# A change to a kernel

A Trainium2 kernel in Tile for eight cores. Each change is traced through the code before it is run; then its result is given, and at the end why.

## The inputs

From the reference program:

~~~python
kernel_name = 'mk_adaln_d1_jaxref_r4_572efa'
~~~

The reference program's inputs, by name, type and shape, before any split over the cores:

~~~text
L0_attn_x: bfloat16 [2, 2048, 256]
L0_attn_Wq: bfloat16 [256, 256]
L0_attn_bq: bfloat16 [256]
L0_attn_Wk: bfloat16 [256, 256]
L0_attn_bk: bfloat16 [256]
L0_attn_Wv: bfloat16 [256, 256]
L0_attn_bv: bfloat16 [256]
L0_attn_Wo: bfloat16 [256, 256]
L0_attn_bo: bfloat16 [256]
L0_ffn_w1: bfloat16 [8, 256, 128]
L0_ffn_b1: bfloat16 [8, 128]
L0_ffn_w2: bfloat16 [8, 128, 256]
L0_ffn_b2: bfloat16 [8, 256]
L0_ffn_centroids: bfloat16 [8, 256]
L0_ffn_w_route: bfloat16 [8, 256]
L0_c: bfloat16 [2, 256]
L0_wmod: bfloat16 [256, 1536]
~~~

## The kernel

This version passes the check below.

~~~python
from concourse import mybir, bass
from concourse.mybir import AxisListType, EngineType
from concourse.replica_groups import get_cc_xor_peer_info
F32 = mybir.dt.float32
BF = mybir.dt.bfloat16
A = mybir.AluOpType
ACT = mybir.ActivationFunctionType
def input_shard_spec():
    return {
        "L0_attn_x": ("core_a", ("core_b", "hbm"), None),
        "L0_c": ("core_a", None),
    }
def kernel(tc, ins, outs):
    nc = tc.nc
    V, S, P, T, SP = nc.vector, nc.scalar, nc.gpsimd, nc.tensor, nc.sync
    out = outs[0]
    groups = [list(range(8))]
    order = {EngineType.PE, EngineType.DVE, EngineType.Activation, EngineType.SP, EngineType.Pool}
    with (
        tc.sbuf_pool(name="k", bufs=1) as k,
        tc.sbuf_pool(name="w", bufs=2) as w,
        tc.psum_pool(name="ps", bufs=1) as ps,
    ):
        y = k.tile([128, 4, 256], BF, name="y")
        every = [k.tile([128, 8, 256], BF, name=f"every{t}") for t in range(4)]
        with tc.manual_schedule(engines=order):
            x = k.tile([128, 4, 256], BF, name="x")
            xv = ins["L0_attn_x"][0, :, :].rearrange("(p t) e -> p t e", t=4)
            rowc = k.tile([2, 128], BF, name="rowc")
            rows = k.tile([12, 128], BF, name="rows")
            wm = k.tile([128, 2, 1536], BF, name="wm")
            wmv = ins["L0_wmod"][:, :].rearrange("(k p) n -> p k n", p=128)
            wk = k.tile([128, 2, 256], BF, name="wk")
            wv = k.tile([128, 2, 256], BF, name="wv")
            wq = k.tile([128, 2, 256], BF, name="wq")
            wo = k.tile([128, 2, 256], BF, name="wo")
            brow = k.tile([128, 512], BF, name="brow")
            w1 = k.tile([128, 8, 2, 128], BF, name="w1")
            w2 = k.tile([128, 8, 256], BF, name="w2")
            b2 = k.tile([128, 256], BF, name="b2")
            cen = k.tile([8, 256], BF, name="cen")
            wr = k.tile([8, 256], BF, name="wr")
            def wnat(n):
                return ins[n][:, :].rearrange("(c p) i -> p c i", p=128)
            def halves(n):
                return ins[n][:].rearrange("(k p) -> k p", p=128)
            dma = SP.dma_start
            dum = k.tile([128, 512], BF, name="dum")
            V.memset(dum[:], 0.0)
            ones = k.tile([128, 128], BF, name="ones")
            pid = nc.vector.partition_id()
            r0 = nc.vector.snap((pid // 4) * 4)
            V.memset(ones[:], 1.0)
            V.memset(brow[:], 0.0)
            V.memset(b2[:], 0.0)
            gpad = k.tile([128, 4, 128], BF, name="gpad")
            V.memset(gpad[:], 0.0)
            sel = k.tile([128, 128], BF, name="sel")
            V.memset(sel[:], 0.0)
            V.memset(sel[0:1, :], 1.0)
            dma(out=x[:, 0:2, :], in_=xv[:, 0:2, :])
            dma(out=rowc[:], in_=ins["L0_c"][:, :].rearrange("b (k p) -> (b k) p", p=128))
            dma(out=x[:, 2:4, :], in_=xv[:, 2:4, :])
            dma(out=wk[:], in_=wnat("L0_attn_Wk"))
            dma(out=wv[:], in_=wnat("L0_attn_Wv"))
            dma(out=wm[:, :, 0:512], in_=wmv[:, :, 0:512])
            dma(out=brow[0:1, 0:256], in_=ins["L0_attn_bk"][:].unsqueeze(0))
            dma(out=brow[0:1, 256:512], in_=ins["L0_attn_bv"][:].unsqueeze(0))
            dma(out=wq[:], in_=wnat("L0_attn_Wq"))
            dma(out=rows[0:2, :], in_=halves("L0_attn_bq"))
            dma(out=rows[2:4, :], in_=halves("L0_attn_bo"))
            dma(out=rows[4:12, :], in_=ins["L0_ffn_b1"][:, :])
            dma(out=wm[:, :, 512:1536], in_=wmv[:, :, 512:1536])
            dma(out=wo[:], in_=wnat("L0_attn_Wo"))
            dma(out=cen[:], in_=ins["L0_ffn_centroids"][:, :])
            dma(out=wr[:], in_=ins["L0_ffn_w_route"][:, :])
            dma(out=w2[:], in_=ins["L0_ffn_w2"][:, :, :].rearrange("e h d -> h e d"))
            dma(out=b2[0:8, :], in_=ins["L0_ffn_b2"][:, :])
            dma(out=w1[:], in_=ins["L0_ffn_w1"][:, :, :].rearrange("e (p k) h -> p e k h", k=2))
            warm = k.tile([128, 1], F32, name="warm")
            S.activation(warm[:], ones[:, 0:1], ACT.Exp)
            ident = k.tile([128, 128], BF, name="ident")
            P.memset(ident[:], 0.0)
            P.affine_select(out=ident[:], in_=ident[:], compare_op=A.not_equal, fill=1.0, base=0,
                            pattern=[[-1, 128]], channel_multiplier=1)
            mhalf = k.tile([128, 4], F32, name="mhalf")
            P.memset(mhalf[:], -0.5)
            mask = k.tile([128, 8, 16], F32, name="mask")
            P.memset(mask[:], 1.0)
            P.affine_select(out=mask[:], in_=mask[:], compare_op=A.is_ge, fill=0.0, base=0,
                            pattern=[[-16, 8], [0, 16]], channel_multiplier=1)
            P.affine_select(out=mask[:], in_=mask[:], compare_op=A.is_ge, fill=0.0, base=15,
                            pattern=[[16, 8], [0, 16]], channel_multiplier=-1)
            kvp = ps.tile([128, 512], F32, tag="m", bufs=2, name="kvp")
            idle = [kvp, True]
            def dummies(n, cols=256):
                for _ in range(n):
                    c = 512 if idle[1] else cols
                    T.matmul(idle[0][:, 0:c], dum[:, 0:128], dum[:, 0:c], start=idle[1], stop=False, skip_group_check=True)
                    idle[1] = False
            dummies(4, 512)
            def ln_stats(src, nt, nm, before_aggr=None, between=None, before_eps=None):
                st = w.tile([128, nt, 6], F32, name="st" + nm)
                mv = w.tile([128, nt, 2], F32, name="mv" + nm)
                for i in range(nt):
                    if i == 1 and between:
                        between()
                    V.bn_stats(st[:, i, :], src[:, i, :])
                if before_aggr:
                    before_aggr()
                for i in range(nt):
                    V.bn_aggr(mv[:, i, :], st[:, i, :])
                if before_eps:
                    before_eps()
                ve = w.tile([128, nt], F32, name="ve" + nm)
                V.tensor_scalar(ve[:], mv[:, :, 1], 1e-5, None, op0=A.add)
                rs = w.tile([128, nt], F32, name="rs" + nm)
                P.tensor_tensor(rs[:], ve[:], mhalf[:, 0:nt], op=A.pow)
                return mv, rs
            def norm(dst, src, mv, rs, i):
                V.tensor_scalar(dst[:, i, :], src[:, i, :], mv[:, i, 0:1], rs[:, i:i + 1], op0=A.subtract, op1=A.mult)
            hT = k.tile([128, 2, 512], BF, name="hT")
            aff1 = k.tile([128, 4], F32, name="aff1")
            ln, xns, kvs_, ems = {}, {}, {}, {}
            def norm1(t):
                xns[t] = k.tile([128, 1, 256], BF, name=f"xn{t}")
                mv, rs = ln[t // 2]
                V.tensor_scalar(xns[t][:, 0, :], x[:, t, :], mv[:, t % 2, 0:1], rs[:, t % 2:t % 2 + 1], op0=A.subtract, op1=A.mult)
            xps = {}
            def flip(t):
                xps[t] = ps.tile([128, 2, 128], BF, tag="tp", bufs=2, name="xp")
                for kk in range(2):
                    T.transpose(xps[t][:, kk, :], xns[t][:, 0, kk * 128:kk * 128 + 128], ident[:])
            def modulate(t):
                sl = slice(t * 128, t * 128 + 128)
                for kk in range(2):
                    if t % 2:
                        S.activation(hT[:, kk, sl], xps[t][:, kk, :], ACT.Identity, bias=aff1[:, kk:kk + 1], scale=aff1[:, 2 + kk:3 + kk])
                    else:
                        V.tensor_scalar(hT[:, kk, sl], xps[t][:, kk, :], aff1[:, 2 + kk:3 + kk], aff1[:, kk:kk + 1], op0=A.mult, op1=A.add)
            def mod_mm(chunks, nm, step=1):
                n = len(chunks) * 2
                mp = ps.tile([128, n, 2], F32, tag="m", bufs=2, name="mp" + nm)
                for j in range(n):
                    base = chunks[j // 2] * 256
                    cols = slice(base + (j % 2) * 128, base + (j % 2) * 128 + 128) if step == 1 else slice(base + j % 2, base + 256, 2)
                    for kk in range(2):
                        T.matmul(mp[:, j, :], wm[:, kk, cols], shl[:, kk, :], start=(kk == 0), stop=(kk == 1))
                return mp
            cTp = ps.tile([128, 2], BF, tag="m", bufs=2, name="cTp")
            T.transpose(cTp[:], rowc[:], ident[0:2, 0:2])
            cT = k.tile([128, 2], F32, name="cT")
            th = k.tile([128, 2], F32, name="th")
            ln[0] = ln_stats(x[:, 0:2, :], 2, "a0", lambda: V.tensor_copy(cT[:], cTp[:]))
            S.activation(th[:], cT[:], ACT.Tanh, scale=0.5)
            s2 = k.tile([128, 2], F32, name="s2")
            shl = k.tile([128, 2, 2], BF, name="shl")
            V.scalar_tensor_tensor(s2[:], th[:], 1.0, cT[:], op0=A.add, op1=A.mult)
            def mid_a():
                V.tensor_copy(shl[:, :, 0], s2[:])
            def mid_b():
                V.tensor_tensor(shl[:, :, 1], s2[:], shl[:, :, 0], op=A.subtract)
            ln[1] = ln_stats(x[:, 2:4, :], 2, "a1", mid_b, mid_a, lambda: norm1(0))
            norm1(1)
            wkvT = k.tile([128, 2, 512], BF, name="wkvT")
            dummies(4)
            for i, wt in enumerate((wk, wv)):
                tp = ps.tile([128, 2, 256], BF, tag="AB"[i], bufs=2, name="tpkv")
                for c in range(2):
                    for kk in range(2):
                        T.transpose(tp[:, kk, c * 128:c * 128 + 128], wt[:, c, kk * 128:kk * 128 + 128], ident[:])
                S.copy(wkvT[:, :, i * 256:i * 256 + 256], tp[:])
            dummies(1)
            mpa = mod_mm((0, 1), "a")
            flip(0)
            dummies(1)
            flip(1)
            m_a = k.tile([128, 4], F32, name="m_a")
            V.tensor_reduce(m_a[:], mpa[:], axis=AxisListType.X, op=A.add)
            V.tensor_scalar(aff1[:, 2:4], m_a[:, 2:4], 0.5, 1.0, op0=A.mult, op1=A.add)
            V.tensor_scalar(aff1[:, 0:2], m_a[:, 0:2], 0.5, None, op0=A.mult)
            modulate(0)
            norm1(2)
            norm1(3)
            allst = k.tile([128, 8, 66], BF, name="allst")
            exchange = tc.collective(replica_groups=groups, shared_outs=[allst[:]], sems=1)
            cc = exchange.__enter__()
            Vt = k.tile([128, 4, 256], BF, name="Vt")
            Rt = k.tile([128, 4, 256], BF, name="Rt")
            Et = k.tile([128, 4, 256], BF, name="Et")
            def state(t):
                for src in (Rt, Et):
                    for g in range(2):
                        gs = slice(g * 128, g * 128 + 128)
                        T.matmul(kvp[:, gs], Vt[:, t, gs], src[:, t, gs], start=False, stop=False, skip_group_check=True)
                    for g in range(2):
                        gs = slice(g * 128, g * 128 + 128)
                        T.matmul(kvp[:, 256 + g:257 + g], src[:, t, gs], ones[:, 0:1], start=False, stop=(t == 3 and src is Et), skip_group_check=True)
            def project_bias(b):
                kv = [ps.tile([128, 2, 256], F32, tag=tag, bufs=2, name="kv" + tag) for tag in "AB"]
                for t in (b, b + 2):
                    kvs_[t] = [kv[0][:, t // 2, :], kv[1][:, t // 2, :]]
                for i in range(2):
                    T.matmul(kv[i][:], sel[:], brow[:, i * 256:i * 256 + 256].unsqueeze(1).to_broadcast([128, 2, 256]), start=True, stop=False, skip_group_check=True)
            def project(t):
                for i in range(2):
                    for kk in range(2):
                        T.matmul(kvs_[t][i], hT[:, kk, t * 128:t * 128 + 128], wkvT[:, kk, i * 256:i * 256 + 256], start=False, stop=(kk == 1), skip_group_check=True)
            ems = {}
            def feat_min(t):
                ems[t] = w.tile([128, 256], BF, name="em")
                V.tensor_scalar(ems[t][:], kvs_[t][0], 0.0, None, op0=A.min)
            def feat_max(t):
                V.tensor_scalar(Rt[:, t, :], kvs_[t][0], 0.0, None, op0=A.max)
            def feat_act(t):
                S.copy(Vt[:, t, :], kvs_[t][1])
                S.activation(Et[:, t, :], ems[t][:], ACT.Exp)
            t1 = k.tile([128, 2, 512], BF, name="t1")
            QT = k.tile([128, 2, 512], BF, name="QT")
            mone = k.tile([128, 1], F32, name="mone")
            P.memset(mone[:], -1.0)
            wqT = k.tile([128, 2, 256], BF, name="wqT")
            rcol = k.tile([128, 12], F32, name="rcol")
            bq1 = k.tile([128, 2], F32, name="bq1")
            eqs, qps = {}, {}
            tpq_ = []
            def q_weights():
                tpq = ps.tile([128, 2, 256], BF, tag="m", bufs=2, name="tpq")
                tpq_.append(tpq)
                for c in range(2):
                    for kk in range(2):
                        T.transpose(tpq[:, kk, c * 128:c * 128 + 128], wq[:, c, kk * 128:kk * 128 + 128], ident[:])
            def q_bias():
                rowT = ps.tile([128, 12], BF, tag="m", bufs=2, name="rowT")
                T.transpose(rowT[:], rows[:], ident[0:12, 0:12])
                rowT_.append(rowT)
            rowT_ = []
            def q_bias2():
                S.copy(rcol[:], rowT_[0][:])
                P.tensor_scalar(bq1[:], rcol[:, 0:2], 1.0, None, op0=A.add)
            def q_mm(h):
                hs = slice(h * 256, h * 256 + 256)
                for c in range(2):
                    qps[h, c] = ps.tile([128, 256], F32, tag=("tp", "B")[h], bufs=2, name="qp")
                    for kk in range(2):
                        T.matmul(qps[h, c][:], wqT[:, kk, c * 128:c * 128 + 128], hT[:, kk, hs], start=(kk == 0), stop=(kk == 1))
            def q_evac(h, c):
                hs = slice(h * 256, h * 256 + 256)
                if c == 0:
                    S.activation(t1[:, 0, hs], qps[h, 0][:], ACT.Identity, bias=bq1[:, 0:1])
                else:
                    V.tensor_scalar(t1[:, 1, hs], qps[h, 1][:], bq1[:, 1:2], None, op0=A.add)
            def q_exp(h):
                hs = slice(h * 256, h * 256 + 256)
                eqs[h] = w.tile([128, 2, 256], BF, name="eq")
                V.tensor_scalar(eqs[h][:], t1[:, :, hs], 1.0, None, op0=A.min)
                S.activation(eqs[h][:], eqs[h][:], ACT.Exp, bias=mone[:])
            def q_max(h):
                hs = slice(h * 256, h * 256 + 256)
                V.tensor_tensor(QT[:, :, hs], t1[:, :, hs], eqs[h][:], op=A.max)
            woT = k.tile([128, 2, 256], BF, name="woT")
            dga = k.tile([128, 2, 128], BF, name="dga")
            dgb = k.tile([128, 2, 128], BF, name="dgb")
            wos = k.tile([128, 2, 256], BF, name="wos")
            aff2 = k.tile([128, 4], F32, name="aff2")
            m_r = k.tile([128, 4, 2], F32, name="m_r")
            gab = k.tile([128, 2, 2], F32, name="gab")
            sgn = k.tile([128, 2, 2], F32, name="sgn")
            gboc = k.tile([128, 2], F32, name="gboc")
            def mod_gates():
                mp = ps.tile([128, 4, 2], F32, tag="m", bufs=2, name="mpg")
                for j in range(4):
                    base = (2, 5)[j // 2] * 256 + (j % 2) * 128
                    for kk in range(2):
                        T.matmul(mp[:, j, :], wm[:, kk, base:base + 128], shl[:, kk, :], start=(kk == 0), stop=(kk == 1))
                return mp
            def mod_gates2(mp):
                V.tensor_reduce(m_r[:, 0:2].rearrange("p a b -> p (a b)"), mp[:], axis=AxisListType.X, op=A.add)
                g = m_r[:, 0:2, :]
                P.tensor_scalar(sgn[:], g, 0.0, 0.5, op0=A.is_ge, op1=A.subtract)
                P.tensor_tensor(gab[:], sgn[:], g, op=A.mult)
                P.tensor_scalar(gab[:], gab[:], 2.0, 0.5, op0=A.mult, op1=A.max)
                P.tensor_tensor(gab[:], gab[:], sgn[:], op=A.mult)
                P.tensor_tensor(wos[:], wo[:], gab[:, 0, :].unsqueeze(2).to_broadcast([128, 2, 256]), op=A.mult)
            def mod_ffn():
                mp = ps.tile([128, 4, 2], F32, tag="m", bufs=2, name="mpf")
                for j in range(4):
                    base = (3, 4)[j // 2] * 256
                    for kk in range(2):
                        T.matmul(mp[:, j, :], wm[:, kk, base + j % 2:base + 256:2], shl[:, kk, :], start=(kk == 0), stop=(kk == 1))
                return mp
            def mod_ffn2(mp):
                V.tensor_reduce(m_r[:, 2:4].rearrange("p a b -> p (a b)"), mp[:], axis=AxisListType.X, op=A.add)
            def aff2_cols():
                P.tensor_scalar(aff2[:, 0:2], m_r[:, 2, :], 0.5, None, op0=A.mult)
                P.tensor_scalar(aff2[:, 2:4], m_r[:, 3, :], 0.5, 1.0, op0=A.mult, op1=A.add)
            def diag(dst, cols):
                P.tensor_tensor(dst[:], ident[:].unsqueeze(1).to_broadcast([128, 2, 128]), cols.unsqueeze(2).to_broadcast([128, 2, 128]), op=A.mult)
            tpo_ = []
            def wo_T_mm():
                tpo = ps.tile([128, 2, 256], BF, tag="B", bufs=2, name="tpo")
                tpo_.append(tpo)
                for c in range(2):
                    for kk in range(2):
                        T.transpose(tpo[:, kk, c * 128:c * 128 + 128], wos[:, c, kk * 128:kk * 128 + 128], ident[:])
            gb = k.tile([128, 256], F32, name="gb")
            def gb_rows():
                gbp = ps.tile([128, 256], F32, tag="B", bufs=2, name="gbp")
                for c in range(2):
                    T.matmul(gbp[:, c * 128:c * 128 + 128], ones[:], dgb[:, c, :], start=True, stop=True)
                S.copy(gb[:], gbp[:])
            w2g = k.tile([128, 8, 256], BF, name="w2g")
            b2g = k.tile([128, 256], BF, name="b2g")
            def w2_gate(lo, hi):
                for e in range(lo, hi):
                    P.tensor_tensor(w2g[:, e, :], w2[:, e, :], gb[:], op=A.mult)
            csq = k.tile([8, 256], F32, name="csq")
            css = k.tile([8, 1], F32, name="css")
            crn = k.tile([8, 1], F32, name="crn")
            cn = k.tile([8, 256], BF, name="cn")
            rT = k.tile([128, 2, 16], BF, name="rT")
            def router1():
                S.activation(csq[:], cen[:], ACT.Square, accum_out=css[:])
                P.tensor_scalar(css[:], css[:], 1e-24, None, op0=A.max)
                P.tensor_tensor(crn[:], css[:], mhalf[0:8, 0:1], op=A.pow)
            def router2():
                tpr = ps.tile([128, 2, 16], BF, tag="tp", bufs=2, name="tpr")
                for kk in range(2):
                    T.transpose(tpr[:, kk, 0:8], wr[:, kk:256:2], ident[0:8, 0:8])
                    T.transpose(tpr[:, kk, 8:16], cn[:, kk:256:2], ident[0:8, 0:8])
                S.copy(rT[:], tpr[:])
            project_bias(0)
            dummies(1)
            modulate(1)
            project(0)
            q_bias()
            feat_min(0)
            feat_max(0)
            feat_act(0)
            q_bias2()
            flip(2)
            project_bias(1)
            flip(3)
            project(1)
            modulate(2)
            modulate(3)
            feat_min(1)
            feat_max(1)
            feat_act(1)
            project(2)
            mpg = mod_gates()
            mod_gates2(mpg)
            state(0)
            project(3)
            feat_min(2)
            feat_max(2)
            feat_act(2)
            state(1)
            q_weights()
            P.tensor_tensor(gboc[:], rcol[:, 2:4], gab[:, 0, :], op=A.mult)
            feat_min(3)
            feat_max(3)
            feat_act(3)
            S.copy(wqT[:], tpq_[0][:])
            state(2)
            state(3)
            q_mm(0)
            q_mm(1)
            diag(dga, gboc[:])
            st = k.tile([128, 66], BF, name="kvst")
            for q in range(4):
                qs = slice(q * 32, q * 32 + 32)
                o = st[qs, 0:64].rearrange("p (g d) -> p g d", g=2)
                i_ = kvp[qs, 0:256].rearrange("p (g d) -> p g d", g=2)[:, :, q * 32:q * 32 + 32]
                V.tensor_copy(o, i_)
            V.tensor_copy(st[:, 64:66], kvp[:, 256:258])
            (recv,) = cc.sems
            inc = cc.remote_dma_broadcast_einops(allst[:], st[:], remote_sem=recv, repeat="R p f -> S p R f")
            cc.wait_inc(recv, inc, acquire=[allst[:]])
            exchange.__exit__(None, None, None)
            idle[:] = [ps.tile([128, 512], F32, tag="m", bufs=2, name="zeros"), True]
            q_evac(0, 0)
            q_evac(0, 1)
            mpf = mod_ffn()
            q_evac(1, 0)
            q_exp(0)
            q_evac(1, 1)
            wo_T_mm()
            mod_ffn2(mpf)
            S.copy(woT[:], tpo_[0][:])
            q_exp(1)
            aff2_cols()
            acc = []
            for h in range(2):
                ac = ps.tile([128, 2, 256], F32, tag="A", bufs=2, name=f"acc{h}")
                acc.append(ac)
                for i in range(2):
                    T.matmul(ac[:, i, :], ident[:], x[:, 2 * h + i, :], start=(i == 0), stop=False, skip_group_check=True)
                    for c in range(2):
                        T.matmul(ac[:, i, c * 128:c * 128 + 128], ones[:], dga[:, c, :], start=False, stop=False, skip_group_check=True)
            dummies(4)
            ksb = k.tile([128, 2, 8], BF, name="ksb")
            kss = k.tile([128, 2], F32, name="kss")
            V.tensor_reduce(kss[:], allst[:, bass.ds(r0, 4), 64:66].rearrange("p r f -> p f r"), axis=AxisListType.X, op=A.add)
            V.tensor_tensor(ksb[:], kss[:].unsqueeze(2).to_broadcast([128, 2, 8]),
                            mask[:, :, 0].unsqueeze(1).to_broadcast([128, 2, 8]), op=A.mult)
            q_max(0)
            dps = []
            def den_mm(h):
                dp = ps.tile([128, 2, 16], F32, tag="m", bufs=2, name="dp")
                dps.append(dp)
                for i in range(2):
                    t = 2 * h + i
                    for g in range(2):
                        T.matmul(dp[:, i, g * 8:g * 8 + 8], QT[:, g, t * 128:t * 128 + 128], ksb[:, g, :], start=True, stop=True)
            den_mm(0)
            diag(dgb, gab[:, 1, :])
            gb_rows()
            router1()
            dummies(7)
            w2_gate(0, 4)
            kvs = k.tile([128, 2, 32], F32, name="kvs")
            V.tensor_reduce(kvs[:].rearrange("p g d -> p (g d)"), allst[:, bass.ds(r0, 4), 0:64].rearrange("p r f -> p f r"), axis=AxisListType.X, op=A.add)
            kvb = k.tile([128, 2, 4, 32], BF, name="kvb")
            m32 = mask[:].rearrange("p (q a) d -> p q (a d)", a=2)
            des, drs, Zs, zps = [], [], [], []
            def den1(h):
                de = w.tile([128, 2, 16], F32, name="de")
                V.tensor_scalar(de[:], dps[h][:], 1e-6, None, op0=A.add)
                des.append(de)
            def den2(h):
                dr = w.tile([128, 2, 16], F32, name="dr")
                V.reciprocal(dr[:], des[h][:])
                drs.append(dr)
            def den3(h):
                Z = w.tile([128, 2, 16, 16], BF, name="Z")
                Zs.append(Z)
                V.tensor_copy(Z[:, 0], drs[h][:, 0].unsqueeze(2).to_broadcast([128, 16, 16]))
                S.copy(Z[:, 1], drs[h][:, 1].unsqueeze(2).to_broadcast([128, 16, 16]))
                zp = ps.tile([128, 2, 256], F32, tag="B", bufs=2, name="zp")
                zps.append(zp)
                for i in range(2):
                    for g in range(2):
                        T.matmul(zp[:, g, i * 128:i * 128 + 128], Z[:, i, g * 8:g * 8 + 8].rearrange("p h d -> p (h d)"), ident[:], start=True, stop=True)
            M = k.tile([128, 2, 256], BF, name="M")
            mp = ps.tile([128, 2, 256], F32, tag="tp", bufs=2, name="mprod")
            den1(0)
            den2(0)
            den3(0)
            for g in range(2):
                V.tensor_tensor(kvb[:, g], kvs[:, g].unsqueeze(1).to_broadcast([128, 4, 32]), m32, op=A.mult)
                T.matmul(mp[:, g, :], kvb[:, g].rearrange("p q d -> p (q d)"), woT[:, g, :], start=True, stop=True)
            S.copy(M[:], mp[:])
            q_max(1)
            den_mm(1)
            def attend1(h):
                qz = w.tile([128, 2, 256], BF, name="qz")
                V.tensor_tensor(qz[:], zps[h][:], QT[:, :, h * 256:h * 256 + 256], op=A.mult)
                return qz
            def attend2(h, qz):
                for i in range(2):
                    for g in range(2):
                        T.matmul(acc[h][:, i, :], qz[:, g, i * 128:i * 128 + 128], M[:, g, :], start=False, stop=False, skip_group_check=True)
            dummies(3)
            qz0 = attend1(0)
            attend2(0, qz0)
            den1(1)
            den2(1)
            dummies(1)
            den3(1)
            dummies(7)
            S.activation(warm[:], QT[:, 1, 0:1], ACT.Gelu)
            h2T = k.tile([128, 2, 512], BF, name="h2T")
            nmr = k.tile([128, 2], F32, name="nmr")
            def ln2(h):
                return ln_stats(acc[h], 2, "b")
            xn2 = {}
            def norm2(h, mv, rs, tiles=(0, 1)):
                if tiles[0] == 0:
                    xn2[h] = w.tile([128, 2, 256], BF, name="xn2")
                xn = xn2[h]
                if h == 0:
                    V.scalar_tensor_tensor(nmr[:], mv[:, :, 0], -1.0, rs[:], op0=A.mult, op1=A.mult)
                for i in tiles:
                    if h == 0:
                        S.activation(xn[:, i, :], acc[h][:, i, :], ACT.Identity, bias=nmr[:, i:i + 1], scale=rs[:, i:i + 1])
                    else:
                        norm(xn, acc[h], mv, rs, i)
            xp2 = {}
            def flip2(h):
                xp2[h] = [ps.tile([128, 256], BF, tag="B", bufs=2, name="xp2") for _ in range(2)]
                for i in range(2):
                    for kk in range(2):
                        T.transpose(xp2[h][kk][:, i * 128:i * 128 + 128], xn2[h][:, i, kk:256:2], ident[:])
            def modulate2(h, kk):
                sl = slice(h * 256, h * 256 + 256)
                if kk:
                    S.activation(h2T[:, 1, sl], xp2[h][1][:], ACT.Identity, bias=aff2[:, 1:2], scale=aff2[:, 3:4])
                else:
                    V.tensor_scalar(h2T[:, 0, sl], xp2[h][0][:], aff2[:, 2:3], aff2[:, 0:1], op0=A.mult, op1=A.add)
            ges = [k.tile([128, 8, 256], BF, name=f"ge{h}") for h in range(2)]
            def up(h, e):
                sl = slice(h * 256, h * 256 + 256)
                hp = ps.tile([128, 256], F32, tag="m" if (8 * h + e) % 3 == 2 else "tp", bufs=2, name="hp")
                for kk in range(2):
                    T.matmul(hp[:], w1[:, e, kk, :], h2T[:, kk, sl], start=(kk == 0), stop=(kk == 1))
                S.activation(ges[h][:, e, :], hp[:], ACT.Gelu, bias=rcol[:, 4 + e:5 + e])
            def route_sq(h):
                sl = slice(h * 256, h * 256 + 256)
                sq = w.tile([128, 2, 256], BF, name="sq")
                V.tensor_tensor(sq[:], h2T[:, :, sl], h2T[:, :, sl], op=A.mult)
                return sq
            def route_mm(h, sq):
                lp = ps.tile([128, 2, 17], F32, tag="m", bufs=2, name="lp")
                for i in range(2):
                    t = 2 * h + i
                    for kk in range(2):
                        T.matmul(lp[:, i, 0:16], h2T[:, kk, t * 128:t * 128 + 128], rT[:, kk, :], start=(kk == 0), stop=(kk == 1))
                    for kk in range(2):
                        T.matmul(lp[:, i, 16:17], sq[:, kk, i * 128:i * 128 + 128], ones[:, 0:1], start=(kk == 0), stop=(kk == 1))
                return lp
            def route_rn(lp):
                ss = w.tile([128, 2], F32, name="ss")
                V.tensor_scalar(ss[:], lp[:, :, 16], 1e-24, None, op0=A.max)
                rn = w.tile([128, 2], F32, name="rn")
                P.tensor_tensor(rn[:], ss[:], mhalf[:, 0:2], op=A.pow)
                lps = w.tile([128, 2, 16], F32, name="lps")
                V.tensor_copy(lps[:], lp[:, :, 0:16])
                return lps, rn
            def route2(h, lp, rn):
                L = w.tile([128, 2, 8], F32, name="L")
                m8 = w.tile([128, 2, 8], F32, name="m8")
                for i in range(2):
                    V.scalar_tensor_tensor(L[:, i, :], lp[:, i, 8:16], rn[:, i:i + 1], lp[:, i, 0:8], op0=A.mult, op1=A.add)
                for i in range(2):
                    V.max(m8[:, i, :], L[:, i, :])
                mk = w.tile([128, 2, 8], F32, name="mk")
                mid = w.tile([128, 2], F32, name="mid")
                V.tensor_tensor(mid[:], m8[:, :, 0], m8[:, :, 1], op=A.add)
                V.tensor_tensor(mk[:], L[:], m8[:, :, 1:2].to_broadcast([128, 2, 8]), op=A.is_ge)
                dd = w.tile([128, 2, 8], F32, name="dd")
                V.scalar_tensor_tensor(dd[:], mid[:].unsqueeze(2).to_broadcast([128, 2, 8]), -0.5, L[:], op0=A.mult, op1=A.add)
                return dd, mk
            def route_tanh(dd):
                gt = w.tile([128, 2, 8], F32, name="gt")
                S.activation(gt[:], dd[:], ACT.Tanh)
                return gt
            def route3(h, gt, mk):
                gu = w.tile([128, 2, 8], F32, name="gu")
                gs_ = w.tile([128, 2], F32, name="gsum")
                for i in range(2):
                    V.scalar_tensor_tensor(gu[:, i, :], gt[:, i, :], 1.0, mk[:, i, :], op0=A.add, op1=A.mult, accum_out=gs_[:, i:i + 1])
                gr = w.tile([128, 2], F32, name="gr")
                V.reciprocal(gr[:], gs_[:])
                V.tensor_tensor(gpad[:, 2 * h:2 * h + 2, 0:8], gu[:], gr[:].unsqueeze(2).to_broadcast([128, 2, 8]), op=A.mult)
            def gbias(h):
                gTp = ps.tile([128, 2, 128], BF, tag="m", bufs=2, name="gTp")
                for i in range(2):
                    T.transpose(gTp[:, i, :], gpad[:, 2 * h + i, :], ident[:])
                gT = w.tile([128, 2, 128], BF, name="gT")
                V.tensor_copy(gT[:], gTp[:])
                return gT
            def gates(t, q):
                gp = ps.tile([128, 4, 128], F32, tag="B", bufs=2, name="gp")
                for j in range(4):
                    e = 4 * q + j
                    T.matmul(gp[:, j, :], gpad[:, t, e:e + 1].to_broadcast([128, 128]), ident[:], start=True, stop=True)
                hg = w.tile([128, 4, 128], BF, name="hg", bufs=4)
                V.tensor_tensor(hg[:], gp[:], ges[t // 2][:, 4 * q:4 * q + 4, (t % 2) * 128:(t % 2) * 128 + 128], op=A.mult)
                return hg
            def down(t, q, hg):
                a = acc[t // 2][:, t % 2, :]
                for j in range(4):
                    T.matmul(a, hg[:, j, :], w2g[:, 4 * q + j, :], start=False, stop=(q == 1 and j == 3), skip_group_check=True)
            def downb(t, gT):
                T.matmul(acc[t // 2][:, t % 2, :], gT[:, t % 2, :], b2g[:], start=False, stop=False, skip_group_check=True)
            def finish(t):
                S.copy(y[:, t, :], acc[t // 2][:, t % 2, :])
            a0 = ln_stats(acc[0], 2, "b")
            attend2(1, attend1(1))
            V.tensor_scalar(cn[:], cen[:], crn[:], None, op0=A.mult)
            dummies(3)
            norm2(0, *a0)
            router2()
            dummies(1)
            a1 = ln_stats(acc[1], 2, "b")
            flip2(0)
            modulate2(0, 0)
            modulate2(0, 1)
            idle[:] = [acc[0][:].rearrange("p i d -> p (i d)"), False]
            dummies(4)
            up(0, 0)
            sq0 = route_sq(0)
            up(0, 1)
            norm2(1, *a1, tiles=(0,))
            lp0 = route_mm(0, sq0)
            up(0, 2)
            rn0 = route_rn(lp0)
            norm2(1, *a1, tiles=(1,))
            dummies(1)
            up(0, 3)
            dummies(1)
            flip2(1)
            up(0, 4)
            dd0, mk0 = route2(0, *rn0)
            modulate2(1, 1)
            modulate2(1, 0)
            dummies(1)
            up(0, 5)
            gt0 = route_tanh(dd0)
            sq1 = route_sq(1)
            route3(0, gt0, mk0)
            dummies(1)
            up(0, 6)
            lp1 = route_mm(1, sq1)
            w2_gate(4, 7)
            up(0, 7)
            dummies(2)
            h00 = gates(0, 0)
            rn1 = route_rn(lp1)
            w2_gate(7, 8)
            P.tensor_tensor(b2g[:], b2[:], gb[:], op=A.mult)
            up(1, 0)
            h10 = gates(1, 0)
            up(1, 1)
            dd1, mk1 = route2(1, *rn1)
            down(0, 0, h00)
            up(1, 2)
            gt1 = route_tanh(dd1)
            gT0 = gbias(0)
            h01 = gates(0, 1)
            down(1, 0, h10)
            route3(1, gt1, mk1)
            up(1, 3)
            h11 = gates(1, 1)
            downb(0, gT0)
            downb(1, gT0)
            up(1, 4)
            down(0, 1, h01)
            h20 = gates(2, 0)
            up(1, 5)
            down(1, 1, h11)
            gT1 = gbias(1)
            up(1, 6)
            h30 = gates(3, 0)
            up(1, 7)
            finish(0)
            finish(1)
            downb(2, gT1)
            downb(3, gT1)
            down(2, 0, h20)
            h21 = gates(2, 1)
            down(3, 0, h30)
            h31 = gates(3, 1)
            down(2, 1, h21)
            finish(2)
            dummies(1)
            down(3, 1, h31)
            finish(3)
        ov = out[:, :, :].rearrange("b (q p t) e -> p (b q) t e", q=4, p=128)
        with tc.collective(replica_groups=groups, shared_outs=[e[:] for e in every], sems=4) as cc:
            for arm in tc.SwitchCoreId([EngineType.Pool, EngineType.SP], n=128):
                me = arm.logical % 8
                if me == 0:
                    cc.wait_entry_barrier(synchronizes=[e[:] for e in every])
                    tot = sum(bin(get_cc_xor_peer_info(arm.logical, r).peer_dma_mask).count("1") for r in range(1, 8))
                    for t in range(4):
                        SP.dma_start(out=ov[:, 0, t, :], in_=y[:, t, :])
                        cc.wait_inc(cc.sems[t], tot, acquire=[every[t][:]])
                        SP.dma_start(out=ov[:, 1:8, t, :], in_=every[t][:, 1:8, :])
                else:
                    peer = get_cc_xor_peer_info(arm.logical, me)
                    for t in range(4):
                        cc.remote_dma(every[t][:, me, :], y[:, t, :], remote_sem=cc.sems[t], pid=peer.peer_pid,
                                      routing_id=peer.peer_routing_id, dma_engine_mask=peer.peer_dma_mask)
~~~

## The check

Each version is built for the chip and then run in the instruction-level simulator with its race detector on. The run must end, and the outputs must be finite and agree with the reference within bounds. A version can fail by a data race, a semaphore race, a deadlock, NaN or inf, wrong values, a read of memory that it has not written, or a refusal by the build. The simulator fills memory that was never written with NaN and refuses most reads of bytes that still belong to an earlier tile. Tile gives a tile its slot at its first write; tiles of one tag take their slots in the order in which the code first writes them, while other ready work may be reordered; a deadlock over slots is found when the kernel is built.

## Change 1, to the kernel above

~~~diff
--- before.py
+++ after.py
@@ -250,10 +250,12 @@
                     S.activation(t1[:, 0, hs], qps[h, 0][:], ACT.Identity, bias=bq1[:, 0:1])
                 else:
                     V.tensor_scalar(t1[:, 1, hs], qps[h, 1][:], bq1[:, 1:2], None, op0=A.add)
-            def q_exp(h):
+            def q_min(h):
                 hs = slice(h * 256, h * 256 + 256)
                 eqs[h] = w.tile([128, 2, 256], BF, name="eq")
                 V.tensor_scalar(eqs[h][:], t1[:, :, hs], 1.0, None, op0=A.min)
+            def q_exp(h):
+                hs = slice(h * 256, h * 256 + 256)
                 S.activation(eqs[h][:], eqs[h][:], ACT.Exp, bias=mone[:])
             def q_max(h):
                 hs = slice(h * 256, h * 256 + 256)
@@ -383,13 +385,11 @@
             q_evac(0, 1)
             mpf = mod_ffn()
             q_evac(1, 0)
+            q_min(0)
             q_exp(0)
             q_evac(1, 1)
             wo_T_mm()
-            mod_ffn2(mpf)
             S.copy(woT[:], tpo_[0][:])
-            q_exp(1)
-            aff2_cols()
             acc = []
             for h in range(2):
                 ac = ps.tile([128, 2, 256], F32, tag="A", bufs=2, name=f"acc{h}")
@@ -398,10 +398,12 @@
                     T.matmul(ac[:, i, :], ident[:], x[:, 2 * h + i, :], start=(i == 0), stop=False, skip_group_check=True)
                     for c in range(2):
                         T.matmul(ac[:, i, c * 128:c * 128 + 128], ones[:], dga[:, c, :], start=False, stop=False, skip_group_check=True)
-            dummies(4)
+            dummies(3)
             ksb = k.tile([128, 2, 8], BF, name="ksb")
             kss = k.tile([128, 2], F32, name="kss")
             V.tensor_reduce(kss[:], allst[:, bass.ds(r0, 4), 64:66].rearrange("p r f -> p f r"), axis=AxisListType.X, op=A.add)
+            q_min(1)
+            q_exp(1)
             V.tensor_tensor(ksb[:], kss[:].unsqueeze(2).to_broadcast([128, 2, 8]),
                             mask[:, :, 0].unsqueeze(1).to_broadcast([128, 2, 8]), op=A.mult)
             q_max(0)
@@ -414,15 +416,16 @@
                     for g in range(2):
                         T.matmul(dp[:, i, g * 8:g * 8 + 8], QT[:, g, t * 128:t * 128 + 128], ksb[:, g, :], start=True, stop=True)
             den_mm(0)
-            diag(dgb, gab[:, 1, :])
-            gb_rows()
-            router1()
-            dummies(7)
-            w2_gate(0, 4)
             kvs = k.tile([128, 2, 32], F32, name="kvs")
             V.tensor_reduce(kvs[:].rearrange("p g d -> p (g d)"), allst[:, bass.ds(r0, 4), 0:64].rearrange("p r f -> p f r"), axis=AxisListType.X, op=A.add)
             kvb = k.tile([128, 2, 4, 32], BF, name="kvb")
             m32 = mask[:].rearrange("p (q a) d -> p q (a d)", a=2)
+            P.tensor_tensor(kvb[:].rearrange("p g q d -> p g (q d)").rearrange("p g (q d) -> p g q d", q=4), kvs[:].unsqueeze(2).to_broadcast([128, 2, 4, 32]), m32.unsqueeze(1).to_broadcast([128, 2, 4, 32]), op=A.mult)
+            mod_ffn2(mpf)
+            diag(dgb, gab[:, 1, :])
+            router1()
+            aff2_cols()
+            dummies(5)
             des, drs, Zs, zps = [], [], [], []
             def den1(h):
                 de = w.tile([128, 2, 16], F32, name="de")
@@ -437,61 +440,78 @@
                 Zs.append(Z)
                 V.tensor_copy(Z[:, 0], drs[h][:, 0].unsqueeze(2).to_broadcast([128, 16, 16]))
                 S.copy(Z[:, 1], drs[h][:, 1].unsqueeze(2).to_broadcast([128, 16, 16]))
+            def zmm(h):
                 zp = ps.tile([128, 2, 256], F32, tag="B", bufs=2, name="zp")
                 zps.append(zp)
                 for i in range(2):
                     for g in range(2):
-                        T.matmul(zp[:, g, i * 128:i * 128 + 128], Z[:, i, g * 8:g * 8 + 8].rearrange("p h d -> p (h d)"), ident[:], start=True, stop=True)
+                        T.matmul(zp[:, g, i * 128:i * 128 + 128], Zs[h][:, i, g * 8:g * 8 + 8].rearrange("p h d -> p (h d)"), ident[:], start=True, stop=True)
             M = k.tile([128, 2, 256], BF, name="M")
             mp = ps.tile([128, 2, 256], F32, tag="tp", bufs=2, name="mprod")
             den1(0)
             den2(0)
             den3(0)
             for g in range(2):
-                V.tensor_tensor(kvb[:, g], kvs[:, g].unsqueeze(1).to_broadcast([128, 4, 32]), m32, op=A.mult)
                 T.matmul(mp[:, g, :], kvb[:, g].rearrange("p q d -> p (q d)"), woT[:, g, :], start=True, stop=True)
             S.copy(M[:], mp[:])
             q_max(1)
+            zmm(0)
             den_mm(1)
-            def attend1(h):
-                qz = w.tile([128, 2, 256], BF, name="qz")
-                V.tensor_tensor(qz[:], zps[h][:], QT[:, :, h * 256:h * 256 + 256], op=A.mult)
+            gb_rows()
+            def attend1(t):
+                i = t % 2
+                qz = w.tile([128, 2, 128], BF, name="qz", bufs=4)
+                V.tensor_tensor(qz[:], zps[t // 2][:, :, i * 128:i * 128 + 128], QT[:, :, t * 128:t * 128 + 128], op=A.mult)
                 return qz
-            def attend2(h, qz):
-                for i in range(2):
-                    for g in range(2):
-                        T.matmul(acc[h][:, i, :], qz[:, g, i * 128:i * 128 + 128], M[:, g, :], start=False, stop=False, skip_group_check=True)
+            def attend2(t, qz):
+                for g in range(2):
+                    T.matmul(acc[t // 2][:, t % 2, :], qz[:, g, :], M[:, g, :], start=False, stop=False, skip_group_check=True)
+            sts, mvs, ves, rss, nms, xn2 = {}, {}, {}, {}, {}, {}
+            def ln_a(t):
+                sts[t] = w.tile([128, 6], F32, name="st2", bufs=4)
+                V.bn_stats(sts[t][:], acc[t // 2][:, t % 2, :])
+            def ln_b(t):
+                mvs[t] = w.tile([128, 2], F32, name="mv2", bufs=4)
+                V.bn_aggr(mvs[t][:], sts[t][:])
+            def ln_c(t):
+                ves[t] = w.tile([128, 1], F32, name="ve2", bufs=4)
+                V.tensor_scalar(ves[t][:], mvs[t][:, 1:2], 1e-5, None, op0=A.add)
+                rss[t] = w.tile([128, 1], F32, name="rs2", bufs=4)
+                P.tensor_tensor(rss[t][:], ves[t][:], mhalf[:, 0:1], op=A.pow)
+            def ln_d(t):
+                xn2[t] = w.tile([128, 256], BF, name="xn2", bufs=4)
+                if t < 2:
+                    nms[t] = w.tile([128, 1], F32, name="nm2", bufs=2)
+                    V.scalar_tensor_tensor(nms[t][:], mvs[t][:, 0:1], -1.0, rss[t][:], op0=A.mult, op1=A.mult)
+                    S.activation(xn2[t][:], acc[0][:, t, :], ACT.Identity, bias=nms[t][:], scale=rss[t][:])
+                else:
+                    V.tensor_scalar(xn2[t][:], acc[1][:, t % 2, :], mvs[t][:, 0:1], rss[t][:], op0=A.subtract, op1=A.mult)
             dummies(3)
             qz0 = attend1(0)
+            qz1 = attend1(1)
             attend2(0, qz0)
+            attend2(1, qz1)
+            ln_a(0)
             den1(1)
+            ln_b(0)
+            ln_a(1)
+            ln_c(0)
             den2(1)
-            dummies(1)
+            ln_b(1)
             den3(1)
-            dummies(7)
+            ln_c(1)
+            dummies(2)
+            zmm(1)
             S.activation(warm[:], QT[:, 1, 0:1], ACT.Gelu)
+            w2_gate(0, 3)
             h2T = k.tile([128, 2, 512], BF, name="h2T")
-            nmr = k.tile([128, 2], F32, name="nmr")
-            def ln2(h):
-                return ln_stats(acc[h], 2, "b")
-            xn2 = {}
-            def norm2(h, mv, rs, tiles=(0, 1)):
-                if tiles[0] == 0:
-                    xn2[h] = w.tile([128, 2, 256], BF, name="xn2")
-                xn = xn2[h]
-                if h == 0:
-                    V.scalar_tensor_tensor(nmr[:], mv[:, :, 0], -1.0, rs[:], op0=A.mult, op1=A.mult)
-                for i in tiles:
-                    if h == 0:
-                        S.activation(xn[:, i, :], acc[h][:, i, :], ACT.Identity, bias=nmr[:, i:i + 1], scale=rs[:, i:i + 1])
-                    else:
-                        norm(xn, acc[h], mv, rs, i)
             xp2 = {}
-            def flip2(h):
-                xp2[h] = [ps.tile([128, 256], BF, tag="B", bufs=2, name="xp2") for _ in range(2)]
-                for i in range(2):
-                    for kk in range(2):
-                        T.transpose(xp2[h][kk][:, i * 128:i * 128 + 128], xn2[h][:, i, kk:256:2], ident[:])
+            def flip2(t):
+                h = t // 2
+                if t % 2 == 0:
+                    xp2[h] = [ps.tile([128, 256], BF, tag="B", bufs=2, name="xp2") for _ in range(2)]
+                for kk in range(2):
+                    T.transpose(xp2[h][kk][:, (t % 2) * 128:(t % 2) * 128 + 128], xn2[t][:, kk:256:2], ident[:])
             def modulate2(h, kk):
                 sl = slice(h * 256, h * 256 + 256)
                 if kk:
@@ -576,15 +596,25 @@
                 T.matmul(acc[t // 2][:, t % 2, :], gT[:, t % 2, :], b2g[:], start=False, stop=False, skip_group_check=True)
             def finish(t):
                 S.copy(y[:, t, :], acc[t // 2][:, t % 2, :])
-            a0 = ln_stats(acc[0], 2, "b")
-            attend2(1, attend1(1))
+            dummies(4)
+            ln_d(0)
+            ln_d(1)
+            qz2 = attend1(2)
+            qz3 = attend1(3)
             V.tensor_scalar(cn[:], cen[:], crn[:], None, op0=A.mult)
-            dummies(3)
-            norm2(0, *a0)
+            attend2(2, qz2)
+            attend2(3, qz3)
+            ln_a(2)
+            ln_b(2)
+            ln_a(3)
+            ln_c(2)
+            ln_b(3)
+            ln_c(3)
             router2()
-            dummies(1)
-            a1 = ln_stats(acc[1], 2, "b")
+            dummies(2)
             flip2(0)
+            dummies(2)
+            flip2(1)
             modulate2(0, 0)
             modulate2(0, 1)
             idle[:] = [acc[0][:].rearrange("p i d -> p (i d)"), False]
@@ -592,18 +622,18 @@
             up(0, 0)
             sq0 = route_sq(0)
             up(0, 1)
-            norm2(1, *a1, tiles=(0,))
+            ln_d(2)
             lp0 = route_mm(0, sq0)
             up(0, 2)
             rn0 = route_rn(lp0)
-            norm2(1, *a1, tiles=(1,))
+            ln_d(3)
             dummies(1)
             up(0, 3)
-            dummies(1)
-            flip2(1)
+            flip2(2)
+            flip2(3)
+            modulate2(1, 1)
             up(0, 4)
             dd0, mk0 = route2(0, *rn0)
-            modulate2(1, 1)
             modulate2(1, 0)
             dummies(1)
             up(0, 5)
@@ -613,7 +643,7 @@
             dummies(1)
             up(0, 6)
             lp1 = route_mm(1, sq1)
-            w2_gate(4, 7)
+            w2_gate(3, 7)
             up(0, 7)
             dummies(2)
             h00 = gates(0, 0)
@@ -621,31 +651,31 @@
             w2_gate(7, 8)
             P.tensor_tensor(b2g[:], b2[:], gb[:], op=A.mult)
             up(1, 0)
-            h10 = gates(1, 0)
+            h01 = gates(0, 1)
             up(1, 1)
             dd1, mk1 = route2(1, *rn1)
             down(0, 0, h00)
             up(1, 2)
             gt1 = route_tanh(dd1)
             gT0 = gbias(0)
-            h01 = gates(0, 1)
-            down(1, 0, h10)
+            h10 = gates(1, 0)
+            downb(0, gT0)
+            downb(1, gT0)
+            down(0, 1, h01)
+            finish(0)
             route3(1, gt1, mk1)
             up(1, 3)
             h11 = gates(1, 1)
-            downb(0, gT0)
-            downb(1, gT0)
             up(1, 4)
-            down(0, 1, h01)
+            down(1, 0, h10)
             h20 = gates(2, 0)
             up(1, 5)
             down(1, 1, h11)
             gT1 = gbias(1)
             up(1, 6)
+            finish(1)
             h30 = gates(3, 0)
             up(1, 7)
-            finish(0)
-            finish(1)
             downb(2, gT1)
             downb(3, gT1)
             down(2, 0, h20)
~~~

### Trace

1. The diff, hunk by hunk.
- `q_exp` is split: `q_min` (V) and `q_exp` (S), on tile `eq` (2 slots).
- `mod_ffn2(mpf)`, `aff2_cols()` and the second min/exp move later; `dummies(4)` becomes 3.
- After `den_mm(0)`: `kvb` is built by one P instruction; `mod_ffn2`, `diag(dgb)`, `router1`, `aff2_cols` follow; `gb_rows` moves behind `den_mm(1)`.
- `den3` loses its matmuls to `zmm` (tag B); attention and the second layer norm go per tile, with `st2`, `mv2`, `ve2`, `rs2`, `nm2`, `xn2`, `qz`.
- `flip2` goes per tile; `ln_d` replaces `norm2`; `w2_gate` splits 0:3, 3:7, 7:8.
- `gates`, `downb`, `down` and `finish(0)`, `finish(1)` are reordered.

2. Tag m, two slots. `mpf` is first written in `mod_ffn()`. `zeros` is first written in `dummies(3)`, after the `kvp` reads. `dp` for `den_mm(0)` then needs a slot, but `zeros` lives through later dummies and `mpf` is read only in `mod_ffn2`, now later in the code. Is this a deadlock? T blocks at `den_mm(0)` until V runs the `mpf` reduce. V before that reduce: the `kss` reduce, `q_min(1)`, `ksb`, `q_max(0)`, the `kvs` reduce. These need the exchange, the `q_evac` results and `eqs[0]` from S. S before that: `q_evac(0,0)`, `q_evac(1,0)`, `q_exp(0)`, which need only earlier T matmuls. `mod_ffn2` needs nothing from `dp`. V's first wait on `dp` is `den1(0)`, behind the reduce. No cycle between the engines; it costs a delay. The residual risk is a builder that demands releases in code order; the given rule says other ready work may proceed.

3. Tag m afterwards. `den_mm(1)` needs `dp0` freed: `den1(0)` precedes it. `zeros` is last written by the `dummies(2)` before `flip2(1)`; `dp1` is last read in `den1(1)`. So `lp0` and the hp of `up(0, 2)` find both slots.

4. Tag B. The order is `tpo`, `zp0`, `gbp`, `zp1`, two `xp2`, two `xp2`, then `gp`. `zp0` takes the slot beside `tpo`. `gbp` takes `tpo`'s, read by `S.copy(woT...)` long before. `zp1` in `zmm(1)` follows `S.copy(gb...)` and both `attend1(0)` and `attend1(1)`. `xp2[0]` in `flip2(0)` takes two slots: `zp0`'s or `gbp`'s, and `zp1`'s after `attend1(2)`, `attend1(3)`. `flip2(2)` comes after `modulate2(0, 0)` and `modulate2(0, 1)`. `gates(0, 0)` follows `modulate2(1, 0)`. Every release precedes its demand.

5. Tags tp and A. `mprod` takes a slot after `q_evac(0, *)`; `tpr` takes the other; the first hp tiles follow `S.copy(M...)` and `S.copy(rT...)`. Both `acc` tiles keep tag A.

6. Is the new P instruction legal? Operands are `kvs` [128,2,32], `mask` and `kvb`, all SBUF, so the Trainium skill's PSUM rule, which forbids GpSimd any PSUM access, is not touched. Shapes: `kvs[:].unsqueeze(2)` gives [128,2,1,32] to [128,2,4,32]; `m32` is [128,4,32], unsqueezed to [128,1,4,32] and broadcast. The double rearrange of `kvb` merges and splits contiguous q, d. Free patterns are 2×4×32 with a zero step in one dim of each input: three free dims at most. The scalar-operand page of the Trainium skill names the tensor-tensor layout as three 3-D patterns; the SBUF page takes the partition count separately, so three free dims fit. Values are kvs[p,g,d]·m32[p,q,d], as the removed V loop gave for g = 0 and 1. `kvs` is written by V just above. Both `mp` matmuls follow.

7. Cycle check through S, T, P. S: `q_exp(1)` waits on `q_min(1)`; then `csq`, Z half, M, gb. T: `den_mm(0)`, mprod, `zmm(0)`, `den_mm(1)`, `gb_rows`, `attend2`. mprod waits on `kvb` (P), which waits on V's `kvs` reduce. `zmm(0)` waits on Z from V and S, which wait on `den2(0)`. `gb_rows` waits on `dgb` (P), which needs `gab` only. V's `q_max(1)` precedes `attend1(0)`; V's `den1(1)` waits on `den_mm(1)`, ahead of `attend2(0)` on T. P's `rs2` for tile 0 needs V's `ve2`, and `w2_gate(0, 3)` comes after both pow calls. No arrow turns back.

8. Attention indices. t=0: i=0, zp columns 0:128, QT columns 0:128, `acc[0][:,0]`. t=1: zp 128:256, QT 128:256. t=3: zps[1], i=1, QT 384:512, `acc[1][:,1]`. `zps[1]` is appended in `zmm(1)` before `attend1(2)`. `qz` has four slots for four tiles. These equal the former halves.

9. Norm. `ln_a(0)` reads acc[0] half 0 after `attend2(0)` and `attend2(1)`, both into that bank; Tile orders same-bank pairs of different engines within a tensor, so no collision. `ln_b`, `ln_c`, `ln_d` use each `mvs[t]`, `rss[t]` after its write; for t=0,1 `nms[t]` is -mean·rs, the former `nmr`. t=2,3 subtract then multiply. `flip2(1)` fills columns 128:256 of both tiles before `modulate2` reads all 256. Dummies on acc[0] start only after `ln_d(0)`, `ln_d(1)`, and add zeros.

10. Moved producers. `aff2` is written by P before `modulate2`; `crn` by `router1` before `cn`; `gb` before `w2_gate(0, 3)`. The gate ranges 0:3, 3:7, 7:8 cover all eight rows before `down(0, 0, h00)`. `b2g` precedes `downb`.

11. Tail. acc[0] half 0 gets `down(0,0)`, `downb(0)`, `down(0,1)`, then `finish(0)`: complete. Half 1 gets `downb(1)`, `down(1,0)`, `down(1,1)`, then `finish(1)`: complete. `finish(0)` reads the bank that `down(1, 0)` writes next; the bank dependency holds T back. `hg`, four slots: `h20` reuses h00 after `down(0,0)`, `h30` reuses h01 after `down(0,1)`; `h21` and `h31` follow `down(1,0)` and `down(1,1)`.

12. Space: `xn2` is 4×512 bytes against 2×1024, `qz` likewise; the rest is tens of bytes. Weighing: the riskiest new access is the first write of `dp` while `mpf` is still unread, closed by V reaching the `mpf` reduce without `dp`. No other fault was found; the forecast is a pass, with a small risk of a slot refusal at build.

Verdict before the run: it passes the check (chance of passing: 80 in 100).

### Result

The version passed the check.

## Why change 1 passed

A near version read memory that it had not written, or went out of bounds:

~~~text
concourse.bass_interp.WorkerFailure: Worker process crashed during simulation: 1 (exit code 1), 2 (exit code 1), 3 (exit code 1), 4 (exit code 1), 5 (exit code 1), 6 (exit code 1), 7 (exit code 1), 8 (exit code 1)
Worker 1 raised RuntimeError: Attempt to read data for sbuf tensor gb_278 (id: 72) accessed memory that's uninitialized
(The other workers' errors are in this exception's `raised`, and on stderr.)
~~~

From that version to this one:

~~~diff
--- before.py
+++ after.py
@@ -427,5 +427,4 @@
             aff2_cols()
             dummies(5)
-            w2_gate(0, 1)
             des, drs, Zs, zps = [], [], [], []
             def den1(h):
@@ -505,5 +504,5 @@
             zmm(1)
             S.activation(warm[:], QT[:, 1, 0:1], ACT.Gelu)
-            w2_gate(1, 3)
+            w2_gate(0, 3)
             h2T = k.tile([128, 2, 512], BF, name="h2T")
             xp2 = {}
~~~

The easiest place to break is `gb`. Change 1 moves `gb_rows()`, whose `S.copy(gb[:], gbp[:])` is the only writer of `gb`, from before the `den1`/`zmm` block to just after `den_mm(1)`. The Pool reader that stood ahead of the new place, `w2_gate(0, 4)`, had to move behind it: `w2_gate` reads `gb[:]` in `P.tensor_tensor(w2g[:, e, :], w2[:, e, :], gb[:], op=A.mult)`.

In this version `w2_gate(0, 3)` stands after `S.activation(warm[:], QT[:, 1, 0:1], ACT.Gelu)`, behind `gb_rows()`. `w2_gate(3, 7)`, `w2_gate(7, 8)` and the `b2g` multiply come later still. Each read therefore follows the write in the traced order and receives a dependency on it.

The near version differs only in placing `w2_gate(0, 1)` straight after `dummies(5)`, ahead of `gb_rows()`. No earlier write of `gb` exists for that read to depend on, and the message names `gb_278` as uninitialized.

The rule that decides it is that Tile orders an access only against accesses traced before it. It comes from the described tile access history, and the message agrees. In the kernel before the change, `gb_rows()` stood ahead of `w2_gate(0, 4)`, which protected row 0.

The other delicate place is tag "m": `dp` needs the slot of `mpf`, and the vector engine reaches `mod_ffn2(mpf)` without needing `dp`. The passing build bears that out.

On a chip. No chip run of this version is shown, and a pass in the simulator leaves that open.

The trace in hindsight. The forecast was right. Step 10 decided it: "`gb` before `w2_gate(0, 3)`", although it quoted no line and step 12 ranked the `dp` slot as the riskier place.

Step 7 is false in "waits on `dgb` (P), which needs `gab` only". `diag` also reads `ident`, and its `P.tensor_tensor` follows the `kvb` multiply in Pool's order, so it is queued behind an instruction that waits for `kvs`. No cycle follows, since `kvs` needs neither `dgb` nor `gb`.

Step 2 is false in "which need only earlier T matmuls". `q_exp(0)` reads `eqs[0]`, which `q_min(0)` writes on the vector engine, and `q_evac` and `q_exp` also read `bq1` and `mone` from Pool. All of these writes stand earlier and need no `dp`, so the step's conclusion holds.

Step 6 applied a pattern limit from a Vector page to a Pool instruction; the passing build settles that this instruction is accepted. The pass also settles step 2's doubt about the `mpf` slot.

To carry over. When a change moves the only writer of a tile later, such as `gb_rows()` here, check every part of each split reader, down to one loop index, for a place after that writer in code order.
